# A change to a kernel

A Trainium2 kernel in raw Bass. Each change is traced through the code before it is run; then its result is given, and at the end why.

## The inputs

The reference program's inputs, by name, type and shape:

~~~text
x: float32 [4, 256, 128]
itok_B_0_15: int32 [4]
itok_B_6_14: int32 [4]
L0_cond_down_W: float32 [32, 128]
L0_cond_down_b: float32 [32]
L0_cond_up_W: float32 [128, 32]
L0_cond_up_b: float32 [128]
L0_cond_expert_W: float32 [16, 32, 32]
L0_cond_expert_b: float32 [16, 32]
L0_cond_domain_emb: float32 [16, 32]
L0_cond_ln_gamma: float32 [128]
L0_cond_ln_beta: float32 [128]
L1_cond_ln_g: float32 [128]
L1_cond_ln_b: float32 [128]
L1_cond_subj_emb: float32 [32, 64]
L1_cond_hyp_w1: float32 [64, 128]
L1_cond_hyp_b1: float32 [128]
L1_cond_hyp_w2: float32 [128, 128]
L1_cond_hyp_b2: float32 [128]
L1_cond_sty_w1: float32 [128, 64]
L1_cond_sty_b1: float32 [64]
L1_cond_sty_w2: float32 [64, 256]
L1_cond_sty_b2: float32 [256]
L1_cond_router_w: float32 [128, 8]
L1_cond_exp_w1: float32 [8, 128, 512]
L1_cond_exp_b1: float32 [8, 512]
L1_cond_exp_w2: float32 [8, 512, 128]
L1_cond_exp_b2: float32 [8, 128]
~~~

## The kernel

This version passes the check below. Parts that the changes do not touch are left out, as marked.

~~~python
from contextlib import ExitStack
import numpy as np
import concourse.bass as bass
from concourse import mybir
F32 = mybir.dt.float32
F32R = mybir.dt.float32r
BF16 = mybir.dt.bfloat16
I32 = mybir.dt.int32
ALU = mybir.AluOpType
ACT = mybir.ActivationFunctionType
AX = mybir.AxisListType.X
P = 128
B, S, D = 4, 256, 128
N = B * S
T = S // P
J = B * T
HALVES = 2
HN = N // HALVES
HB = B // HALVES
HJ = J // HALVES
A, DOMAINS = 32, 16
E, FF = 8, 512
FC = FF // P
SUBJ, SE, SH, SC = 32, 64, 128, 64
UNITS = HALVES * FC
RING = 4
LEAD = 3
PRE_ORDER = [(0, 0), (1, 0), (0, 1), (1, 1), (2, 0), (2, 1)]
WARM_LOAD, WARM_NORM = 10, (5, 6, 3, 2)
FEATURE_ROOT = 4
PRE_BLOCKS, PRE_UNITS = len(PRE_ORDER), len(PRE_ORDER) * FC
BLOCKS = PRE_ORDER + [(e, h) for e in range(3, E) for h in range(HALVES)]
N_BLOCKS, N_UNITS = len(BLOCKS), len(BLOCKS) * FC
W_RING = 6
POOL_UNITS = ()
LN_EPS, IN_EPS = 1e-5, 1e-8
C_B1, C_B2 = 0, E * UNITS
C_LNG, C_LNB, C_HB1, C_HB2, C_SB1, C_SBG, C_SBB, C_DB = range(C_B2 + E, C_B2 + E + 8)
COLS = C_DB + 1
AUG = A + 1
GROUPS = A + 2
SLOT = 64
def kind_of(q):
    if q in POOL_UNITS:
        return "pool"
    if q >= 12 and q % FC == FC - 1:
        return "mixed"
    return "psum"
def units_of(q, *kinds):
    return sum(kind_of(i) in kinds for i in range(q + 1))
class Packed:
    def __init__(self, **widths):
        self.at, self.width = {}, 0
        for name, width in widths.items():
            self.at[name] = (self.width, self.width + width)
            self.width += width
    def of(self, tile, name, rows=P):
        a, b = self.at[name]
        return tile[0:rows, a:b]
EARLY = Packed(down=A, cols=COLS, up=D, up_b=D)
STYLE = Packed(subj=SE, hyp1=SH, hyp2=SH, sty1=SC, sty2=2 * D, router=E)
class Count:
    def __init__(self):
        self.n = 0
    def add(self, k=1):
        self.n += k
        return k
def adapter_moe(nc, xT, ids, tables, early, style, ln_row, w_all, out):
    ctx = ExitStack()
    with ctx:
        def sb(name, shape, dt=F32):
            return ctx.enter_context(nc.sbuf_tensor(name, shape, dt))
        def sem(name):
            return ctx.enter_context(nc.semaphore(name))
# ... lines 75 to 131 left out
        gate_all = sb("gate_all", [P, E, N])
        w_raw = sb("w_raw", [P, E, 2 * FF])
        w_high = sb("w_high", [P, W_RING, 2 * FF], F32R)
        w_low = sb("w_low", [P, W_RING, 2 * FF], F32R)
# ... lines 136 to 142 left out
        out_sb = z
        scratch = nc.dram_tensor("gate_scratch", [E, N], F32, kind="Internal").ap()
        bank = [ctx.enter_context(nc.psum_tensor(f"bank{i}", [P, 512], F32)) for i in range(8)]
        hid_ps = bank[0:RING]
        y_ps = bank[4:6]
        misc = bank[6:8]
        sum_last = [misc[1], bank[0]]
        sum_ps = [bank[i][:, 0:T * D].rearrange("p (t d) -> p t d", d=D) for i in (0, 1, 6, 7)]
        down_ps = bank[2:4]
        up_eff_ps = bank[4][:, 0:HALVES * D]
        zT_ps = [bank[i][:, 0:S] for i in (4, 5, 6, 7)]
        se_ps, hyp1_ps, hyp2_ps, sty1_ps, gam_ps, bet_ps = (
            bank[5][0:r, c:c + B] for r, c in ((SE, 0), (SH, 8), (SH, 16), (SC, 24), (P, 32), (P, 40)))
        logit_ps = misc[0][:, S:S + J * E].rearrange("p (j e) -> p j e", e=E)
        cols = EARLY.of(early_sb, "cols")
        def col(c, rows=P):
            return cols[0:rows, c:c + 1]
        x_loaded = [sem(f"x_loaded{h}") for h in range(HALVES)]
        ids_loaded, tables_loaded, early_loaded = sem("ids_loaded"), sem("tables_loaded"), sem("early_loaded")
        style_loaded, ln0_loaded = sem("style_loaded"), sem("ln0_loaded")
        w_loaded = [sem("w0_loaded"), sem("w1_loaded"), sem("w_loaded")]
        pool_steps = sem("pool_steps")
        busy_ready = sem("busy_ready")
        ident_ready, masks_ready, ones_ready = sem("ident_ready"), sem("masks_ready"), sem("ones_ready")
        vec_steps = sem("vec_steps")
        onehots_ready = sem("onehots_ready")
        w_diag_ready, up_eff_in_psum, up_eff_ready = sem("w_diag_ready"), sem("up_eff_in_psum"), sem("up_eff_ready")
        down_in_psum, gelu_ready, sum_in_psum = sem("down_in_psum"), sem("gelu_ready"), sem("sum_in_psum")
        style_in_psum, style_ready = sem("style_in_psum"), sem("style_ready")
        gamma_beta_ready = sem("gamma_beta_ready")
        soft_in, soft_exp, soft_ln = sem("soft_in"), sem("soft_exp"), sem("soft_ln")
        centred, sum_taken = sem("centred"), sem("sum_taken")
        var_ready, std_ready = sem("var_ready"), sem("std_ready")
        z_affine, z_ready, zT_in_psum = sem("z_affine"), sem("z_ready"), sem("zT_in_psum")
        z_odd_ready = sem("z_odd_ready")
        scale_ready, affine_ready, h_ready = sem("scale_ready"), sem("affine_ready"), sem("h_ready")
        h_even_rounded, h_odd_rounded, h_odd_full = sem("h_even_rounded"), sem("h_odd_rounded"), sem("h_odd_full")
        logits_in_psum, logits_shifted, exps_ready = sem("logits_in_psum"), sem("logits_shifted"), sem("exps_ready")
        gates_ready, gates_T_in_psum, gates_T_ready = sem("gates_ready"), sem("gates_T_in_psum"), sem("gates_T_ready")
        gates_stored = sem("gates_stored")
        gate_loaded = [sem(f"gate{e}_loaded") for e in range(5)]
        w_high_ready, w_low_ready = sem("w_high_ready"), sem("w_low_ready")
        w_high_loaded = [sem(f"w_high{e}_loaded") for e in range(E)]
        hid_in_psum = sem("hid_in_psum")
        relu_steps = sem("relu_steps")
# ... lines 188 to 190 left out
        y_taken, y_added = sem("y_taken"), sem("y_added")
        y_gated_ready, first_added = sem("y_gated_ready"), sem("first_added")
        eps_ready = sem("eps_ready")
        yT_in_psum, out_ready, out_stored = sem("yT_in_psum"), sem("out_ready"), sem("out_stored")
        out_dram = out.rearrange("b (t p) d -> p (b t) d", p=P)
        block = ctx.enter_context(nc.Block())
        def quarter(q):
            return slice(q * 256, (q + 1) * 256)
        def relu_high(q):
            return relu_both(q) - (kind_of(q) == "psum")
        def relu_both(q):
            return 2 * units_of(q, "pool", "psum") + units_of(q, "mixed")
        def low_ready(q):
            if kind_of(q) == "pool":
                return low_pool, units_of(q, "pool")
            return low_vector, units_of(q, "psum", "mixed")
        def b1_col(q):
            e, h = BLOCKS[q // FC]
            return C_B1 + e * UNITS + h * FC + q % FC
        def b2_col(k):
            return col(C_B2 + BLOCKS[k][0])
        @block.sync
        def _(sp):
            sp.dma_start(ids_i[:, :], ids).then_inc(ids_loaded, 16)
            sp.dma_start(xT_sb[:, 0:HN], xT[:, 0:HN]).then_inc(x_loaded[0], 16)
            sp.dma_start(style_sb[:, :], style).then_inc(style_loaded, 16)
            sp.dma_start(ln0_sb[:, :, :], ln_row.rearrange("a b d -> a (b d)")[0, :].partition_broadcast(P)
                         ).then_inc(ln0_loaded, 16)
            for e in range(2):
                sp.dma_start(w_raw[:, e, :], w_all[:, e, :]).then_inc(w_loaded[e], 16)
            sp.wait_ge(w_high_loaded[1], 16)
            sp.dma_start(w_raw[:, 2:E, :], w_all[:, 2:E, :]).then_inc(w_loaded[2], 16)
            sp.wait_ge(gates_T_ready, 1)
            sp.dma_start(scratch.rearrange("e (j p) -> (e j) p", p=P), gates_T[:, :]).then_inc(gates_stored, 16)
            sp.wait_ge(gates_stored, 16)
            for first, end in ((3, 4), (0, 1), (1, 2), (2, 3), (4, E)):
                sp.dma_start(gate_all[:, first:end, :],
                             scratch[first:end, :].rearrange("e n -> (e n)").partition_broadcast(P)
                             ).then_inc(gate_loaded[first], 16)
            for b, samples in ((0, HB), (HB, 1), (HB + 1, 1)):
                sp.wait_ge(out_ready, b + samples)
                js = slice(b * T, (b + samples) * T)
                sp.dma_start(out_dram[:, js, :], out_sb[:, js, :]).then_inc(out_stored, 16)
            sp.wait_ge(out_stored, 16 * 3)
        @block.gpsimd
        def _(pool):
            steps = Count()
            def split_low(e, q):
                pool.wait_ge(w_loaded[min(e, 2)], 16)
                if e == 0:
                    pool.wait_ge(w_high_ready, q + 1)
                else:
                    pool.wait_ge(w_high_loaded[e], 16)
                nc.gpsimd.tensor_tensor(w_low[:, e % W_RING, quarter(q)], w_raw[:, e, quarter(q)],
                                        w_high[:, e % W_RING, quarter(q)].bitcast(F32), ALU.subtract
                                        ).then_inc(w_low_ready, 1)
            def add_block(k):
                h = BLOCKS[k][1]
                pool.wait_ge(y_taken, k + 1)
                if k - PRE_BLOCKS >= HALVES:
                    pool.wait_ge(y_added, k - PRE_BLOCKS - 1)
                nc.gpsimd.tensor_tensor(y_sum[:, h, :], y_sum[:, h, :], y_part[:, h, :], ALU.add).then_inc(y_added, 1)
            nc.gpsimd.memset(ident[:, :], 0.0).then_inc(pool_steps, steps.add())
            nc.gpsimd.iota(domain_no[:, :], pattern=[[1, DOMAINS]], base=0, channel_multiplier=0,
                           allow_small_or_imprecise_dtypes=True).then_inc(masks_ready, 1)
            pool.wait_ge(pool_steps, steps.n)
            nc.gpsimd.affine_select(out=ident[:, :], in_=ident[:, :], compare_op=ALU.not_equal, fill=1.0,
                                    base=0, pattern=[[-1, P]], channel_multiplier=1).then_inc(ident_ready, 1)
            nc.gpsimd.iota(lane[:, :], pattern=[[0, 1]], base=0, channel_multiplier=1,
# ... lines 260 to 268 left out
            nc.gpsimd.iota(rank[:, :], pattern=[[-1, E]], base=E, channel_multiplier=0,
                           allow_small_or_imprecise_dtypes=True).then_inc(masks_ready, 1)
            def split_hidden(q):
                slot = q % RING
                pool.wait_ge(relu_steps, relu_both(q))
                nc.gpsimd.tensor_tensor(hid_low[:, slot, :], hid_full[:, slot, :], hid_high[:, slot, :].bitcast(F32),
                                        ALU.subtract).then_inc(low_pool, 1)
            def gate_block(k):
                e, h = PRE_ORDER[k]
                pool.wait_ge(gate_loaded[e], 16)
                pool.wait_ge(y_taken, k + 1)
                gate = gate_all[:, e, h * HN:(h + 1) * HN]
                if e == 0:
                    nc.gpsimd.tensor_tensor(y_sum[:, h, :], y_raw[:, k, :], gate, ALU.mult).then_inc(first_added, 1)
                else:
                    pool.wait_ge(first_added, k)
                    nc.gpsimd.tensor_tensor(y_gated[:, :], y_raw[:, k, :], gate, ALU.mult).then_inc(y_gated_ready, 1)
            def add_gated(k):
                e, h = PRE_ORDER[k]
                pool.wait_ge(first_added, k)
                pool.wait_ge(y_gated_ready, sum(i > 0 for i, _ in PRE_ORDER[:k + 1]))
                nc.gpsimd.tensor_tensor(y_sum[:, h, :], y_sum[:, h, :], y_gated[:, :], ALU.add).then_inc(first_added, 1)
            def normalise(b):
                pool.wait_ge(z_affine, b + 1)
                for j in range(b * T, (b + 1) * T):
                    nc.gpsimd.tensor_scalar(z[:, j, :], x1[:, j, :], rstd[:, 1, j:j + 1], z_shift[:, j:j + 1],
                                            ALU.mult, ALU.add).then_inc(z_ready, 1)
            def load_high(e):
                if e >= W_RING:
                    pool.wait_ge(down_done, FC * (1 + max(k for k, (i, _) in enumerate(BLOCKS) if i == e - W_RING)))
                pool.dma_start(w_high[:, e % W_RING, :], w_all[:, e, :]).then_inc(w_high_loaded[e], 16)
            def split_lows(e, quarters=range(4)):
                for q in quarters:
                    split_low(e, q)
            pool.wait_ge(early_loaded, 16)
            load_high(1)
            split_lows(0)
            normalise(0)
            split_lows(1, (0, 1))
            load_high(2)
            load_high(3)
            pool.wait_ge(affine_ready, HB)
            split_lows(1, (2, 3))
            load_high(4)
            load_high(5)
            normalise(2)
            for q in POOL_UNITS:
                split_hidden(q)
            pool.wait_ge(affine_ready, B)
            split_lows(2)
            split_lows(3)
            load_high(6)
            load_high(7)
            gate_block(0)
            gate_block(1)
            add_gated(1)
            split_lows(4, (0, 1))
            gate_block(2)
            split_lows(4, (2, 3))
            gate_block(3)
            add_gated(3)
            pool.wait_ge(first_added, 4)
            add_block(6)
            split_lows(5, (0, 1))
            add_block(7)
            split_lows(5, (2, 3))
            gate_block(4)
            add_block(8)
            split_lows(6, (0, 1))
            pool.wait_ge(y_added, 3)
            add_gated(4)
            add_block(9)
            split_lows(6, (2, 3))
            gate_block(5)
            pool.wait_ge(first_added, 5)
            add_block(10)
            pool.wait_ge(y_added, 4)
            add_gated(5)
            split_lows(7)
            pool.wait_ge(first_added, 6)
            for k in range(11, N_BLOCKS - 1):
                add_block(k)
        @block.scalar
        def _(act):
            ac = nc.scalar.activation
            act.dma_start(tables_sb[:, :, :], tables).then_inc(tables_loaded, 16)
            act.dma_start(early_sb[:, :], early).then_inc(early_loaded, 16)
            act.dma_start(xT_sb[:, HN:N], xT[:, HN:N]).then_inc(x_loaded[1], 16)
            nc.scalar.preload_act_table(ACT.Gelu)
            act.wait_ge(early_loaded, 16)
            for b in range(B):
                rows = slice((b % HB) * SLOT, (b % HB) * SLOT + A)
                act.wait_ge(down_in_psum, b + 1)
                ac(hidden[rows, b // HB, :], down_ps[b // HB][rows, 0:S], ACT.Gelu,
                   bias=cols[rows, C_DB:C_DB + 1]).then_inc(gelu_ready, 1)
            nc.scalar.preload_act_table(ACT.Sqrt)
            roots = Count()
            def root(dst, src, scale, bias):
                roots.add()
                act.wait_ge(var_ready, roots.n)
                ac(dst, src, ACT.Sqrt, scale=scale, bias=bias).then_inc(std_ready, 1)
            def token_root(k, js):
                root(std[:, k, js], mv[:, k, js, 1], 1.0, eps[:, 0:1])
            def feature_root(h):
                bs = slice(h * HB, (h + 1) * HB)
                root(t_std[:, bs], t_mv[:, bs, 1], g2[:, 0:1], eps[:, 1:2])
            def tiles(b, n=1):
                return slice(b * T, (b + n) * T)
            def softplus():
                nc.scalar.preload_act_table_set("natural_log_exp_and_others")
                act.wait_ge(soft_in, 1)
                ac(soft[:, 1, :], soft[:, 0, :], ACT.Exp).then_inc(soft_exp, 1)
                act.wait_ge(soft_exp, 1)
                ac(soft[:, 2, :], soft[:, 1, :], ACT.Ln, bias=1.0).then_inc(soft_ln, 1)
                nc.scalar.preload_act_table(ACT.Sqrt)
            def round_h(h):
                b = h * HB
                act.wait_ge(scale_ready, h + 1)
                act.wait_ge(affine_ready, b + 1)
                ac(h_high[:, b, :], zT_ps[b], ACT.Identity, bias=shift_T[:, b:b + 1],
                   scale=scale_T[:, b:b + 1]).then_inc(h_even_rounded, 1)
                b += 1
                act.wait_ge(h_odd_rounded, h + 1)
                ac(h_full[:, b, :], zT_ps[b], ACT.Identity, bias=shift_T[:, b:b + 1],
                   scale=scale_T[:, b:b + 1]).then_inc(h_odd_full, 1)
            def round_first_weights():
                act.wait_ge(w_loaded[0], 16)
                for q in range(4):
                    ac(w_high[:, 0, quarter(q)], w_raw[:, 0, quarter(q)], ACT.Copy).then_inc(w_high_ready, 1)
            def relu_unit(q, between=lambda: None):
                slot = q % RING
                bias = col(b1_col(q))
                act.wait_ge(hid_in_psum, q + 1)
                if kind_of(q) == "pool":
                    ac(hid_full[:, slot, :], hid_ps[slot][:, :], ACT.Relu, bias=bias).then_inc(relu_steps, 1)
                    between()
                    ac(hid_high[:, slot, :], hid_ps[slot][:, :], ACT.Relu, bias=bias).then_inc(relu_steps, 1)
                else:
                    ac(hid_high[:, slot, :], hid_ps[slot][:, :], ACT.Relu, bias=bias).then_inc(relu_steps, 1)
                    between()
                    if kind_of(q) == "psum":
                        ac(hid_ps[slot][:, :], hid_ps[slot][:, :], ACT.Relu, bias=bias).then_inc(relu_steps, 1)
            act.wait_ge(eps_ready, 1)
            token_root(0, tiles(0, 2))
            round_first_weights()
            act.wait_ge(style_in_psum, 4)
            ac(sty1_T[:, :], sty1_ps, ACT.Relu, bias=col(C_SB1, SC)).then_inc(style_ready, 1)
            act.wait_ge(style_in_psum, 6)
            ac(gamma_raw[:, :], gam_ps, ACT.Identity, bias=col(C_SBG)).then_inc(gamma_beta_ready, 1)
            ac(beta_T[:, :], bet_ps, ACT.Identity, bias=col(C_SBB)).then_inc(gamma_beta_ready, 1)
            token_root(1, tiles(0))
            token_root(1, tiles(1))
            softplus()
            feature_root(0)
            round_h(0)
            token_root(0, tiles(2, 2))
            relu_unit(0)
            relu_unit(1, between=lambda: token_root(1, tiles(2)))
            relu_unit(2, between=lambda: token_root(1, tiles(3)))
            relu_unit(3)
            relu_unit(4)
            feature_root(1)
            relu_unit(5)
            round_h(1)
            for q in range(6, 11):
                relu_unit(q)
                if q == 8:
                    nc.scalar.preload_act_table(ACT.Exp)
            act.wait_ge(logits_shifted, 1)
            ac(gt[:, 1, :, :], gt[:, 0, :, :], ACT.Exp).then_inc(exps_ready, 1)
            for q in range(11, N_UNITS):
                relu_unit(q)
                if q == 18:
                    act.wait_ge(gates_T_in_psum, 1)
                    ac(gates_T[:, :], misc[1][0:E * J, 0:P], ACT.Copy).then_inc(gates_T_ready, 1)
        @block.tensor
        def _(pe):
            mm = nc.tensor.matmul
            def down(b):
                if b % HB == 0:
                    pe.wait_ge(x_loaded[b // HB], 16)
                row = (b % HB) * SLOT
                mm(down_ps[b // HB][row:row + A, 0:S], EARLY.of(early_sb, "down"), xT_sb[:, b * S:(b + 1) * S],
                   start=True, stop=True, tile_position=(0, row)).then_inc(down_in_psum, 1)
            def residual(b):
                for t in range(T):
                    mm(sum_ps[b][:, t, :], xT_sb[:, (b * T + t) * P:(b * T + t + 1) * P], ident[:, :],
                       start=(t == 0), stop=False, skip_group_check=True)
            def up(b):
                pe.wait_ge(gelu_ready, b + 1)
                row = (b % HB) * SLOT
                for t in range(T):
                    last = mm(sum_ps[b][:, t, :], hidden[row:row + AUG, b // HB, t * P:(t + 1) * P],
                              up_eff[row:row + AUG, b // HB, :], start=False, stop=True, skip_group_check=True)
                last.then_inc(sum_in_psum, 1)
            def transpose_z(b):
                if b % HB == HB - 1:
                    pe.wait_ge(z_odd_ready, b // HB + 1)
                else:
                    pe.wait_ge(z_ready, T * (b // HB + 1))
                for t in range(T):
                    last = nc.tensor.transpose(zT_ps[b][:, t * P:(t + 1) * P], z[:, b * T + t, :], ident[:, :])
                last.then_inc(zT_in_psum, 1)
            def router(h):
                for j in range(h * HJ, (h + 1) * HJ):
                    last = mm(logit_ps[:, j, :], h_full[:, j // T, (j % T) * P:(j % T + 1) * P],
                              STYLE.of(style_sb, "router"), start=True, stop=True, skip_group_check=True)
                last.then_inc(logits_in_psum, 1)
            def high_pair(ps, e, w, moving_high, first):
                mm(ps, w_low[:, e % W_RING, w], moving_high, start=first, stop=False)
                mm(ps, w_high[:, e % W_RING, w], moving_high, start=False, stop=False)
            def half_of(t, h):
                return t[:, h * HB:(h + 1) * HB, :].rearrange("p b s -> p (b s)")
            def first_highs(q):
                e, h = BLOCKS[q // FC]
                c = q % FC
                if c in (0, 2):
                    pe.wait_ge(w_low_ready, 4 * e + c // 2 + 1)
                high_pair(hid_ps[q % RING][:, :], e, slice(c * P, (c + 1) * P), half_of(h_high, h), True)
            def first_low(q):
                e, h = BLOCKS[q // FC]
                c = q % FC
                mm(hid_ps[q % RING][:, :], w_high[:, e % W_RING, c * P:(c + 1) * P], half_of(h_low, h),
                   start=False, stop=True).then_inc(hid_in_psum, 1)
            def first_product(q):
                first_highs(q)
                first_low(q)
            def second_product(q, between=lambda: None):
                k, c, slot = q // FC, q % FC, q % RING
                e = BLOCKS[k][0]
                if c in (0, 2):
                    pe.wait_ge(w_low_ready, 4 * e + 2 + c // 2 + 1)
                pe.wait_ge(relu_steps, relu_high(q))
                if c == 0 and k >= 2:
                    pe.wait_ge(y_taken, k - 1)
                ps, w = y_ps[k % 2][:, :], slice(FF + c * P, FF + (c + 1) * P)
                high_pair(ps, e, w, hid_high[:, slot, :], c == 0)
                between()
                pe.wait_ge(*low_ready(q))
                mm(ps, w_high[:, e % W_RING, w], hid_low[:, slot, :], start=False, stop=c == FC - 1).then_inc(down_done, 1)
            def warm(n, ps, columns=HN):
                for _ in range(n):
                    mm(ps[:, 0:columns], busy[:, :], busy[:, :].unsqueeze(1).broadcast_to([P, columns // P, P]),
                       start=True, stop=True)
# ... lines 513 to 548 left out
            sty2 = STYLE.of(style_sb, "sty2", SC)
            mm(gam_ps, sty2[:, 0:D], sty1_T[:, :], start=True, stop=True).then_inc(style_in_psum, 1)
            mm(bet_ps, sty2[:, D:2 * D], sty1_T[:, :], start=True, stop=True).then_inc(style_in_psum, 1)
            warm(WARM_NORM[0], bank[3])
            transpose_z(0)
            pe.wait_ge(soft_in, 1)
            transpose_z(1)
            warm(WARM_NORM[1], bank[3])
            pe.wait_ge(std_ready, FEATURE_ROOT)
            warm(WARM_NORM[2], bank[3], S)
            pe.wait_ge(affine_ready, HB)
            warm(WARM_NORM[3], bank[3], S)
            pe.wait_ge(h_even_rounded, 1)
            pe.wait_ge(h_odd_rounded, 1)
            for q in range(3):
                first_highs(q)
            pe.wait_ge(h_ready, 1)
            for q in range(3):
                first_low(q)
            first_product(3)
            pe.wait_ge(sum_taken, T * HB + T)
            router(0)
            second_product(0)
            first_product(4)
            second_product(1, between=lambda: transpose_z(2))
            first_product(5)
            transpose_z(3)
            second_product(2)
            for q in range(6, 8):
                first_product(q)
                second_product(q - LEAD)
            def first_highs_8():
                pe.wait_ge(h_even_rounded, HALVES)
                pe.wait_ge(h_odd_rounded, HALVES)
                first_highs(8)
            second_product(8 - LEAD, between=first_highs_8)
            pe.wait_ge(h_ready, HALVES)
            first_low(8)
            router(1)
            for q in range(9, N_UNITS):
                first_product(q)
                if q == 18:
                    pe.wait_ge(gates_ready, 1)
                    nc.tensor.transpose(misc[1][0:E * J, 0:P], gates[:, :, :].rearrange("p e j -> p (e j)"),
                                        ident[:, :]).then_inc(gates_T_in_psum, 1)
                second_product(q - LEAD)
            for q in range(N_UNITS - LEAD, N_UNITS):
                second_product(q)
            pe.wait_ge(gates_T_ready, 1)
            pe.wait_ge(y_added, N_BLOCKS - 1 - PRE_BLOCKS)
            for j in range(HJ):
                last = nc.tensor.transpose(misc[0][:, j * P:(j + 1) * P], y_sum[:, 0, j * P:(j + 1) * P], ident[:, :])
            last.then_inc(yT_in_psum, 1)
            pe.wait_ge(first_added, PRE_BLOCKS)
            for b in range(HB, B):
                for t in range(T):
                    j = (b - HB) * T + t
                    mm(sum_last[b - HB][:, t * P:(t + 1) * P], y_sum[:, 1, j * P:(j + 1) * P], ident[:, :],
                       start=(t == 0), stop=False, skip_group_check=True)
            for b in range(HB, B):
                pe.wait_ge(y_taken, N_BLOCKS - 1 + b - HB + 1)
                for t in range(T):
# ... lines 611 to 615 left out
        def _(ve):
            v = nc.vector
            steps = Count()
            def own():
                ve.wait_ge(vec_steps, steps.n)
# ... lines 621 to 628 left out
            ve.wait_ge(ids_loaded, 16)
            v.tensor_scalar(dom[:, 1:2], ids_i[:, 0:1], 0.0, float(DOMAINS - 1), ALU.max, ALU.min
                            ).then_inc(vec_steps, steps.add())
            v.tensor_scalar(dom[:, 0:1], ids_i[:, 0:1], 0.0, None, ALU.is_ge).then_inc(vec_steps, steps.add())
# ... lines 633 to 658 left out
            own()
            v.tensor_scalar(subj[:, 2, :], subj[:, 1, :], 0.0, float(SUBJ - 1), ALU.max, ALU.min
                            ).then_inc(vec_steps, steps.add())
            own()
# ... lines 663 to 669 left out
            def style_step(k):
                ve.wait_ge(style_in_psum, k + 1)
                if k == 0:
                    v.tensor_copy(se_T[:, :], se_ps).then_inc(style_ready, 1)
                elif k == 1:
                    v.tensor_scalar(hyp1_T[:, :], hyp1_ps, col(C_HB1), 0.0, ALU.add, ALU.max).then_inc(style_ready, 1)
                else:
                    v.tensor_scalar(hyp2_T[:, :], hyp2_ps, col(C_HB2), None, ALU.add).then_inc(style_ready, 1)
            def minus_abs():
                ve.wait_ge(gamma_beta_ready, 2)
                v.scalar_tensor_tensor(soft[:, 0, :], gamma_raw[:, :], -1.0, gamma_raw[:, :], ALU.mult, ALU.min
                                       ).then_inc(soft_in, 1)
            def softplus(k):
# ... lines 683 to 697 left out
            def after(stage):
                ve.wait_ge(vec_steps, mark[stage])
            def ask(key):
                asked.add()
                root_of[key] = asked.n
            def tiles(b, n=1):
                return range(b * T, (b + n) * T)
            def token_stats(k, b, src):
                for j in tiles(b):
                    v.bn_stats(stats[:, k, j, :], src(j)).then_inc(vec_steps, steps.add())
                mark["stats", k, b] = steps.n
            def token_mv(k, b, n=1):
                for i in range(n * T):
                    token_mv_step(k, b, n, i)
            def token_mv_step(k, b, n, i):
                j = b * T + i
                after(("stats", k, j // T))
                last = v.bn_aggr(mv[:, k, j, :], stats[:, k, j, :])
                if i < n * T - 1:
                    last.then_inc(vec_steps, steps.add())
                else:
                    ask(("token", k, b))
                    last.then_inc(var_ready, 1)
            def sum_stats(b):
                ve.wait_ge(sum_in_psum, b + 1)
                token_stats(0, b, lambda j: sum_ps[b][:, j % T, :])
            def sum_rstd(h):
                js = slice(h * HJ, (h + 1) * HJ)
                ve.wait_ge(std_ready, root_of["token", 0, h * HB])
                v.reciprocal(rstd[:, 0, js], std[:, 0, js]).then_inc(vec_steps, steps.add())
                mark["sum_rstd", h] = steps.n
            def centre(b):
                ve.wait_ge(var_ready, root_of["token", 0, b // HB * HB])
                for j in tiles(b):
                    v.scalar_tensor_tensor(sum_ps[b][:, j % T, :], sum_ps[b][:, j % T, :], mv[:, 0, j, 0:1],
                                           ln0_sb[:, 0, :], ALU.subtract, ALU.mult).then_inc(centred, 1)
            def adapter_out(b):
                after(("sum_rstd", b // HB))
                for j in tiles(b):
                    ve.wait_ge(centred, j + 1)
                    v.scalar_tensor_tensor(x1[:, j, :], sum_ps[b][:, j % T, :], rstd[:, 0, j:j + 1], ln0_sb[:, 1, :],
                                           ALU.mult, ALU.add).then_inc(sum_taken, 1)
            def x1_stats(b, between=None):
                ve.wait_ge(sum_taken, (b + 1) * T)
                for j in tiles(b):
                    v.bn_stats(stats[:, 1, j, :], x1[:, j, :]).then_inc(vec_steps, steps.add())
                    if between is not None and j == b * T:
                        between()
                mark["stats", 1, b] = steps.n
            def x1_rstd(b):
                js = slice(b * T, (b + 1) * T)
                ve.wait_ge(std_ready, root_of["token", 1, b])
                v.reciprocal(rstd[:, 1, js], std[:, 1, js]).then_inc(vec_steps, steps.add())
                mark["x1_rstd", b] = steps.n
            def x1_shift(b):
                js = slice(b * T, (b + 1) * T)
                after(("x1_rstd", b))
                v.scalar_tensor_tensor(z_shift[:, js], mv[:, 1, js, 0], -1.0, rstd[:, 1, js], ALU.mult, ALU.mult
                                       ).then_inc(z_affine, 1)
            def feature_stats(b):
                ve.wait_ge(zT_in_psum, b + 1)
                v.bn_stats(t_stats[:, b, :], zT_ps[b]).then_inc(vec_steps, steps.add())
                mark["f_stats", b] = steps.n
            def feature_mv(h):
                for b in range(h * HB, (h + 1) * HB):
                    after(("f_stats", b))
                    last = v.bn_aggr(t_mv[:, b, :], t_stats[:, b, :])
                    if b % HB < HB - 1:
                        last.then_inc(vec_steps, steps.add())
                last.then_inc(var_ready, 1)
                ask(("feature", h))
            def normalise(b):
                ve.wait_ge(z_affine, b + 1)
                for j in tiles(b):
                    last = v.tensor_scalar(z[:, j, :], x1[:, j, :], rstd[:, 1, j:j + 1], z_shift[:, j:j + 1],
                                           ALU.mult, ALU.add)
                    if j % T < T - 1:
                        last.then_inc(vec_steps, steps.add())
                last.then_inc(z_odd_ready, 1)
            def feature_affine(h, between=lambda k: None):
                bs = slice(h * HB, (h + 1) * HB)
                ve.wait_ge(var_ready, root_of["feature", h])
                v.tensor_scalar(t_off[:, bs], t_mv[:, bs, 0], col(C_LNG), col(C_LNB), ALU.mult, ALU.add
                                ).then_inc(vec_steps, steps.add())
                mark["f_mean", h] = steps.n
                between(0)
                after(("f_mean", h))
                v.tensor_scalar(t_off[:, bs], t_off[:, bs], -1.0, col(C_LNB), ALU.mult, ALU.add
                                ).then_inc(vec_steps, steps.add())
                mark["f_off", h] = steps.n
                between(1)
                after(("f_off", h))
                v.tensor_tensor(t_gain[:, bs], t_off[:, bs], gamma_T[:, bs], ALU.mult).then_inc(vec_steps, steps.add())
                mark["f_gain", h] = steps.n
                ve.wait_ge(std_ready, root_of["feature", h])
                v.reciprocal(t_rstd[:, bs], t_std[:, bs]).then_inc(vec_steps, steps.add())
                mark["f_rstd", h] = steps.n
                between(2)
                after(("f_gain", h))
                after(("f_rstd", h))
                v.tensor_tensor(scale_T[:, bs], gamma_g[:, bs], t_rstd[:, bs], ALU.mult).then_inc(scale_ready, 1)
                for b in range(h * HB, (h + 1) * HB):
                    v.scalar_tensor_tensor(shift_T[:, b:b + 1], t_gain[:, b:b + 1], t_rstd[:, b:b + 1],
                                           beta_T[:, b:b + 1], ALU.mult, ALU.add).then_inc(affine_ready, 1)
            def round_h(h):
                b = h * HB + 1
                ve.wait_ge(scale_ready, h + 1)
                ve.wait_ge(affine_ready, (h + 1) * HB)
                v.tensor_scalar(h_high[:, b, :], zT_ps[b], scale_T[:, b:b + 1], shift_T[:, b:b + 1], ALU.mult, ALU.add
                                ).then_inc(h_odd_rounded, 1)
            def full_h(h):
                b = h * HB
                ve.wait_ge(h_even_rounded, h + 1)
                v.tensor_scalar(h_full[:, b, :], zT_ps[b], scale_T[:, b:b + 1], shift_T[:, b:b + 1], ALU.mult, ALU.add
                                ).then_inc(vec_steps, steps.add())
                mark["h_full", h] = steps.n
            def low_h(h):
                after(("h_full", h))
                b = h * HB
                v.tensor_tensor(h_low[:, b, :], h_full[:, b, :], h_high[:, b, :].bitcast(F32), ALU.subtract
                                ).then_inc(vec_steps, steps.add())
                b += 1
                ve.wait_ge(h_odd_full, h + 1)
                ve.wait_ge(h_odd_rounded, h + 1)
                v.tensor_tensor(h_low[:, b, :], h_full[:, b, :], h_high[:, b, :].bitcast(F32), ALU.subtract
                                ).then_inc(h_ready, 1)
            def split_unit(q):
                slot, kind = q % RING, kind_of(q)
                if kind == "pool":
                    return
                low, high, ps = hid_low[:, slot, :], hid_high[:, slot, :], hid_ps[slot][:, :]
                if kind == "psum":
                    ve.wait_ge(relu_steps, relu_both(q))
                    v.tensor_tensor(low, ps, high.bitcast(F32), ALU.subtract).then_inc(low_vector, 1)
                    return
                ve.wait_ge(relu_steps, relu_high(q))
                v.tensor_scalar(ps, ps, col(b1_col(q)), 0.0, ALU.add, ALU.max).then_inc(vector_relu, 1)
                ve.wait_ge(vector_relu, units_of(q, "mixed"))
                v.tensor_tensor(low, ps, high.bitcast(F32), ALU.subtract).then_inc(low_vector, 1)
            def take_pre(k):
                ve.wait_ge(down_done, FC * (k + 1))
                v.tensor_scalar(y_raw[:, k, :], y_ps[k % 2][:, :], b2_col(k), None, ALU.add).then_inc(y_taken, 1)
            def take_block(k):
                e, h = BLOCKS[k]
                ve.wait_ge(down_done, FC * (k + 1))
                if h == 0:
                    ve.wait_ge(gate_loaded[min(e, 4)], 16)
                if k - PRE_BLOCKS >= HALVES:
                    ve.wait_ge(y_added, k - PRE_BLOCKS - 1)
                v.scalar_tensor_tensor(y_part[:, h, :], y_ps[k % 2][:, :], b2_col(k),
                                       gate_all[:, e, h * HN:(h + 1) * HN], ALU.add, ALU.mult).then_inc(y_taken, 1)
# ... lines 849 to 851 left out
            style_step(1)
            token_mv(0, 0, HB)
            style_step(2)
            ve.wait_ge(ln0_loaded, 16)
# ... lines 856 to 858 left out
            centre(1)
            x1_stats(0)
            adapter_out(1)
            token_mv(1, 0)
            x1_stats(1)
            minus_abs()
            token_mv(1, 1)
            x1_rstd(0)
            x1_shift(0)
            x1_rstd(1)
            sum_stats(2)
            x1_shift(1)
            normalise(1)
            sum_stats(3)
            softplus(0)
            feature_stats(0)
            feature_stats(1)
            softplus(1)
            feature_mv(0)
            softplus(2)
            feature_affine(0, between=lambda k: token_mv_step(0, HB, HB, k))
            token_mv_step(0, HB, HB, 3)
            round_h(0)
            full_h(0)
            low_h(0)
            sum_rstd(1)
            centre(2)
            adapter_out(2)
            x1_stats(2)
            centre(3)
            token_mv(1, 2)
            split_unit(0)
            adapter_out(3)
            x1_rstd(2)
            x1_stats(3, between=lambda: x1_shift(2))
            token_mv(1, 3)
            split_unit(1)
            x1_rstd(3)
            x1_shift(3)
            normalise(3)
            split_unit(2)
            feature_stats(2)
            feature_stats(3)
            feature_mv(1)
            split_unit(3)
            split_unit(4)
            feature_affine(1)
            round_h(1)
            full_h(1)
            low_h(1)
            for q in range(5, 8):
                split_unit(q)
            take_pre(0)
            def bc(a):
                return a.unsqueeze(2).broadcast_to([P, J, E])
            rank_b = rank[:, :].unsqueeze(1).broadcast_to([P, J, E])
            def g_shift():
                ve.wait_ge(logits_in_psum, HALVES)
                v.tensor_reduce(gs[:, 0, :], logit_ps, AX, ALU.max).then_inc(vec_steps, steps.add())
                own()
                v.tensor_tensor(gt[:, 0, :, :], logit_ps, bc(gs[:, 0, :]), ALU.subtract).then_inc(logits_shifted, 1)
            def g_first():
                ve.wait_ge(logits_shifted, 1)
                v.scalar_tensor_tensor(gt[:, 2, :, :], gt[:, 0, :, :], 0.0, rank_b, ALU.is_equal, ALU.mult
                                       ).then_inc(vec_steps, steps.add())
                own()
                v.tensor_reduce(gs[:, 1, :], gt[:, 2, :, :], AX, ALU.max).then_inc(vec_steps, steps.add())
                own()
                v.tensor_tensor(gt[:, 3, :, :], rank_b, bc(gs[:, 1, :]), ALU.is_equal).then_inc(vec_steps, steps.add())
            def g_second():
                ve.wait_ge(exps_ready, 1)
                own()
                v.scalar_tensor_tensor(gt[:, 4, :, :], gt[:, 3, :, :], -2.0, gt[:, 1, :, :], ALU.mult, ALU.add
                                       ).then_inc(vec_steps, steps.add())
                v.tensor_reduce(gs[:, 2, :], gt[:, 1, :, :], AX, ALU.max).then_inc(vec_steps, steps.add())
                own()
                v.tensor_reduce(gs[:, 3, :], gt[:, 4, :, :], AX, ALU.max).then_inc(vec_steps, steps.add())
                own()
                v.tensor_tensor(gt[:, 5, :, :], gt[:, 4, :, :], bc(gs[:, 3, :]), ALU.is_equal).then_inc(vec_steps, steps.add())
                v.tensor_tensor(gs[:, 4, :], gs[:, 2, :], gs[:, 3, :], ALU.add).then_inc(vec_steps, steps.add())
                own()
                v.tensor_tensor(gt[:, 5, :, :], gt[:, 5, :, :], rank_b, ALU.mult).then_inc(vec_steps, steps.add())
                v.reciprocal(gs[:, 4, :], gs[:, 4, :]).then_inc(vec_steps, steps.add())
                own()
                v.tensor_reduce(gs[:, 5, :], gt[:, 5, :, :], AX, ALU.max).then_inc(vec_steps, steps.add())
                v.tensor_tensor(gt[:, 6, :, :], gt[:, 1, :, :], bc(gs[:, 4, :]), ALU.mult).then_inc(vec_steps, steps.add())
                own()
                v.tensor_tensor(gt[:, 7, :, :], rank_b, bc(gs[:, 5, :]), ALU.is_equal).then_inc(vec_steps, steps.add())
            def g_gates():
                own()
                v.tensor_tensor(gt[:, 7, :, :], gt[:, 3, :, :], gt[:, 7, :, :], ALU.add).then_inc(vec_steps, steps.add())
                own()
                v.tensor_tensor(gates[:, :, :].rearrange("p e j -> p j e"), gt[:, 6, :, :], gt[:, 7, :, :], ALU.mult
                                ).then_inc(gates_ready, 1)
            g_shift()
            split_unit(8)
            g_first()
            split_unit(9)
            split_unit(10)
            split_unit(11)
            take_pre(1)
            for q in range(12, N_UNITS):
                split_unit(q)
                if q == 12:
                    g_second()
                    g_gates()
                k = q // FC - 1
                if q % FC == 2 and k < PRE_BLOCKS:
                    take_pre(k)
                elif q % FC == 2:
                    take_block(k)
            ve.wait_ge(down_done, N_UNITS)
            ve.wait_ge(y_added, N_BLOCKS - PRE_BLOCKS - 2)
            for b in range(HB, B):
                s = slice((b - HB) * S, (b - HB + 1) * S)
                v.scalar_tensor_tensor(y_part[:, 1, s], y_ps[1][:, s], b2_col(N_BLOCKS - 1),
                                       gate_all[:, E - 1, b * S:(b + 1) * S], ALU.add, ALU.mult).then_inc(y_taken, 1)
            for b, ps in enumerate((misc[0][:, 0:S], misc[0][:, S:2 * S], sum_last[0][:, 0:S], sum_last[1][:, 0:S])):
                ve.wait_ge(yT_in_psum, max(b, 1))
                v.tensor_tensor(out_sb[:, b * T:(b + 1) * T, :], ps.rearrange("p (t d) -> p t d", d=D),
                                x1[:, b * T:(b + 1) * T, :], ALU.add).then_inc(out_ready, 1)
def _padded(a):
    a = np.asarray(a)
    full = np.zeros((P,) + a.shape[1:], a.dtype)
    full[:a.shape[0]] = a
    return full
def _column(a):
    return _padded(np.reshape(a, (-1, 1)))
def _slots(a):
    full = np.zeros((HB, SLOT), np.asarray(a).dtype)
    full[:, :A] = np.asarray(a)
    return full.reshape(P, 1)
def kernel(x, itok_B_0_15, itok_B_6_14, L0_cond_down_W, L0_cond_down_b, L0_cond_up_W, L0_cond_up_b,
# ... lines 992 to 997 left out
    f = {k: np.asarray(v) for k, v in dict(
        down=L0_cond_down_W, up=L0_cond_up_W, expert=L0_cond_expert_W, b1=L1_cond_exp_b1, w1=L1_cond_exp_w1,
        w2=L1_cond_exp_w2).items()}
    b1 = np.repeat(f["b1"].reshape(E, 1, FC, P), HALVES, axis=1).reshape(E * UNITS, P).T
    cols = np.concatenate([b1, np.asarray(L1_cond_exp_b2).T, _column(L1_cond_ln_g),
                           _column(L1_cond_ln_b), _column(L1_cond_hyp_b1), _column(L1_cond_hyp_b2),
# ... lines 1004 to 1007 left out
    early = np.concatenate([f["down"].T, cols, np.tile(f["up"].T, (B, 1)), up_b], axis=1)
    tables = np.concatenate([f["expert"].transpose(1, 2, 0), np.asarray(L0_cond_expert_b).T[:, None, :],
                             np.asarray(L0_cond_domain_emb).T[:, None, :]], axis=1)
    tables = np.tile(tables, (B, 1, 1))
    ids = np.concatenate([np.repeat(np.asarray(itok_B_0_15), A).reshape(P, 1),
                          np.tile(np.asarray(itok_B_6_14), (P, 1))], axis=1)
    style = np.concatenate([_padded(L1_cond_subj_emb), _padded(L1_cond_hyp_w1), np.asarray(L1_cond_hyp_w2),
                            np.asarray(L1_cond_sty_w1), _padded(L1_cond_sty_w2), np.asarray(L1_cond_router_w)], axis=1)
    w_all = np.concatenate([f["w1"].transpose(1, 0, 2),
                            f["w2"].reshape(E, FC, P, D).transpose(2, 0, 1, 3).reshape(P, E, FF)], axis=2)
    arrays = {
        "xT": np.asarray(x).reshape(N, D).T,
        "ids": ids, "tables": tables, "early": early, "style": style,
        "ln_row": np.stack([np.asarray(L0_cond_ln_gamma), np.asarray(L0_cond_ln_beta)]).reshape(1, 2, D),
        "w_all": w_all,
    }
    arrays = {k + "_dram": np.ascontiguousarray(v) for k, v in arrays.items()}
    nc = bacc.Bacc("TRN2", target_bir_lowering=False, num_devices=1)
    args = [nc.dram_tensor(k, v.shape, mybir.dt.from_np(v.dtype), kind="ExternalInput").ap()
            for k, v in arrays.items()]
    args.append(nc.dram_tensor("out_dram", (B, S, D), F32, kind="ExternalOutput").ap())
# ... lines 1029 to 1032 left out
~~~

## The check

Each version is built for the chip and then run in the instruction-level simulator with its race detector on. The run must end, and the outputs must be finite and agree with the reference within bounds. A version can fail by a data race, a semaphore race, a deadlock, NaN or inf, wrong values, a read of memory that it has not written, or a refusal by the build. The simulator fills memory that was never written with NaN and refuses most reads of bytes that still belong to an earlier tile.

## Change 1, to the kernel above

~~~diff
--- before.py
+++ after.py
@@ -25,7 +25,8 @@
 UNITS = HALVES * FC
 RING = 4
 LEAD = 3
-PRE_ORDER = [(0, 0), (1, 0), (0, 1), (1, 1), (2, 0), (2, 1)]
+PRE_ORDER = [(0, 0), (1, 0), (2, 0), (0, 1), (1, 1), (2, 1)]
+SECOND = PRE_ORDER.index((0, 1)) * FC
 WARM_LOAD, WARM_NORM = 10, (5, 6, 3, 2)
 FEATURE_ROOT = 4
 PRE_BLOCKS, PRE_UNITS = len(PRE_ORDER), len(PRE_ORDER) * FC
@@ -160,7 +161,7 @@
         x_loaded = [sem(f"x_loaded{h}") for h in range(HALVES)]
         ids_loaded, tables_loaded, early_loaded = sem("ids_loaded"), sem("tables_loaded"), sem("early_loaded")
         style_loaded, ln0_loaded = sem("style_loaded"), sem("ln0_loaded")
-        w_loaded = [sem("w0_loaded"), sem("w1_loaded"), sem("w_loaded")]
+        w_loaded = [sem(f"w{e}_loaded") for e in range(3)] + [sem("w_loaded")]
         pool_steps = sem("pool_steps")
         busy_ready = sem("busy_ready")
         ident_ready, masks_ready, ones_ready = sem("ident_ready"), sem("masks_ready"), sem("ones_ready")
@@ -219,7 +220,8 @@
             for e in range(2):
                 sp.dma_start(w_raw[:, e, :], w_all[:, e, :]).then_inc(w_loaded[e], 16)
             sp.wait_ge(w_high_loaded[1], 16)
-            sp.dma_start(w_raw[:, 2:E, :], w_all[:, 2:E, :]).then_inc(w_loaded[2], 16)
+            sp.dma_start(w_raw[:, 2, :], w_all[:, 2, :]).then_inc(w_loaded[2], 16)
+            sp.dma_start(w_raw[:, 3:E, :], w_all[:, 3:E, :]).then_inc(w_loaded[3], 16)
             sp.wait_ge(gates_T_ready, 1)
             sp.dma_start(scratch.rearrange("e (j p) -> (e j) p", p=P), gates_T[:, :]).then_inc(gates_stored, 16)
             sp.wait_ge(gates_stored, 16)
@@ -236,7 +238,7 @@
         def _(pool):
             steps = Count()
             def split_low(e, q):
-                pool.wait_ge(w_loaded[min(e, 2)], 16)
+                pool.wait_ge(w_loaded[min(e, 3)], 16)
                 if e == 0:
                     pool.wait_ge(w_high_ready, q + 1)
                 else:
@@ -311,11 +313,10 @@
             split_lows(1, (2, 3))
             load_high(4)
             load_high(5)
+            split_lows(2, (0, 1))
             normalise(2)
-            for q in POOL_UNITS:
-                split_hidden(q)
+            split_lows(2, (2, 3))
             pool.wait_ge(affine_ready, B)
-            split_lows(2)
             split_lows(3)
             load_high(6)
             load_high(7)
@@ -324,9 +325,9 @@
             add_gated(1)
             split_lows(4, (0, 1))
             gate_block(2)
+            add_gated(2)
             split_lows(4, (2, 3))
             gate_block(3)
-            add_gated(3)
             pool.wait_ge(first_added, 4)
             add_block(6)
             split_lows(5, (0, 1))
@@ -337,10 +338,10 @@
             split_lows(6, (0, 1))
             pool.wait_ge(y_added, 3)
             add_gated(4)
+            pool.wait_ge(first_added, 5)
             add_block(9)
             split_lows(6, (2, 3))
             gate_block(5)
-            pool.wait_ge(first_added, 5)
             add_block(10)
             pool.wait_ge(y_added, 4)
             add_gated(5)
@@ -422,23 +423,23 @@
             feature_root(0)
             round_h(0)
             token_root(0, tiles(2, 2))
-            relu_unit(0)
-            relu_unit(1, between=lambda: token_root(1, tiles(2)))
-            relu_unit(2, between=lambda: token_root(1, tiles(3)))
-            relu_unit(3)
-            relu_unit(4)
-            feature_root(1)
-            relu_unit(5)
+            for q in range(10):
+                if q == 4:
+                    token_root(1, tiles(2))
+                    token_root(1, tiles(3))
+                if q == 8:
+                    feature_root(1)
+                relu_unit(q)
             round_h(1)
-            for q in range(6, 11):
+            for q in range(10, 14):
                 relu_unit(q)
-                if q == 8:
+                if q == 11:
                     nc.scalar.preload_act_table(ACT.Exp)
             act.wait_ge(logits_shifted, 1)
             ac(gt[:, 1, :, :], gt[:, 0, :, :], ACT.Exp).then_inc(exps_ready, 1)
-            for q in range(11, N_UNITS):
+            for q in range(14, N_UNITS):
                 relu_unit(q)
-                if q == 18:
+                if q == 20:
                     act.wait_ge(gates_T_in_psum, 1)
                     ac(gates_T[:, :], misc[1][0:E * J, 0:P], ACT.Copy).then_inc(gates_T_ready, 1)
         @block.tensor
@@ -566,28 +567,32 @@
             for q in range(3):
                 first_low(q)
             first_product(3)
+            second_product(0)
+            first_product(4)
+            second_product(1)
+            for q in range(5, 8):
+                first_product(q)
+                second_product(q - LEAD)
             pe.wait_ge(sum_taken, T * HB + T)
             router(0)
-            second_product(0)
-            first_product(4)
-            second_product(1, between=lambda: transpose_z(2))
-            first_product(5)
+            transpose_z(2)
+            first_product(8)
             transpose_z(3)
-            second_product(2)
-            for q in range(6, 8):
+            second_product(5)
+            for q in range(9, SECOND):
                 first_product(q)
                 second_product(q - LEAD)
-            def first_highs_8():
+            def first_of_second_half():
                 pe.wait_ge(h_even_rounded, HALVES)
                 pe.wait_ge(h_odd_rounded, HALVES)
-                first_highs(8)
-            second_product(8 - LEAD, between=first_highs_8)
+                first_highs(SECOND)
+            second_product(SECOND - LEAD, between=first_of_second_half)
             pe.wait_ge(h_ready, HALVES)
-            first_low(8)
+            first_low(SECOND)
             router(1)
-            for q in range(9, N_UNITS):
+            for q in range(SECOND + 1, N_UNITS):
                 first_product(q)
-                if q == 18:
+                if q == 20:
                     pe.wait_ge(gates_ready, 1)
                     nc.tensor.transpose(misc[1][0:E * J, 0:P], gates[:, :, :].rearrange("p e j -> p (e j)"),
                                         ident[:, :]).then_inc(gates_T_in_psum, 1)
@@ -883,32 +888,39 @@
             low_h(0)
             sum_rstd(1)
             centre(2)
+            split_unit(0)
             adapter_out(2)
             x1_stats(2)
+            split_unit(1)
+            token_mv(1, 2)
             centre(3)
-            token_mv(1, 2)
-            split_unit(0)
             adapter_out(3)
+            split_unit(2)
+            x1_stats(3)
+            token_mv(1, 3)
+            split_unit(3)
             x1_rstd(2)
-            x1_stats(3, between=lambda: x1_shift(2))
-            token_mv(1, 3)
-            split_unit(1)
+            x1_shift(2)
             x1_rstd(3)
             x1_shift(3)
             normalise(3)
-            split_unit(2)
+            split_unit(4)
+            split_unit(5)
             feature_stats(2)
             feature_stats(3)
             feature_mv(1)
-            split_unit(3)
-            split_unit(4)
+            split_unit(6)
+            split_unit(7)
             feature_affine(1)
             round_h(1)
+            split_unit(8)
+            take_pre(0)
             full_h(1)
+            split_unit(9)
             low_h(1)
-            for q in range(5, 8):
-                split_unit(q)
-            take_pre(0)
+            split_unit(10)
+            take_pre(1)
+            split_unit(11)
             def bc(a):
                 return a.unsqueeze(2).broadcast_to([P, J, E])
             rank_b = rank[:, :].unsqueeze(1).broadcast_to([P, J, E])
@@ -951,15 +963,11 @@
                 v.tensor_tensor(gates[:, :, :].rearrange("p e j -> p j e"), gt[:, 6, :, :], gt[:, 7, :, :], ALU.mult
                                 ).then_inc(gates_ready, 1)
             g_shift()
-            split_unit(8)
+            split_unit(12)
             g_first()
-            split_unit(9)
-            split_unit(10)
-            split_unit(11)
-            take_pre(1)
-            for q in range(12, N_UNITS):
+            for q in range(13, N_UNITS):
                 split_unit(q)
-                if q == 12:
+                if q == 15:
                     g_second()
                     g_gates()
                 k = q // FC - 1
~~~

### Trace

1. The diff, hunk by hunk.
 - `PRE_ORDER` becomes (0,0),(1,0),(2,0),(0,1),(1,1),(2,1), and `SECOND` = 3*4 = 12.
 - `w_loaded` gains a fourth semaphore, and the SP load of `w_raw[:, 2:E]` splits in two.
 - `split_low` waits on `w_loaded[min(e, 3)]`.
 - Pool: `split_lows(2)` moves around `normalise(2)`, and the empty `POOL_UNITS` loop goes. `add_gated(2)` replaces `add_gated(3)`, and the `first_added` 5 wait moves up before `add_block(9)`.
 - Scalar: roots and relus are re-ordered, `round_h(1)` comes after unit 9, Exp after unit 13, the gate copy after unit 20.
 - PE: `router(0)`, `transpose_z(2)` and `transpose_z(3)` come later, the second half starts at unit 12, the gate transpose is at 20.
 - Vector: splits, statistics and `take_pre(0)`, `take_pre(1)` are interleaved anew, and the gate arithmetic follows unit 15.

2. Weight loads. For e=2 the wait is on `w_loaded[2]`, incremented by the DMA of `w_raw[:, 2, :]`. For e=3..7 it is on `w_loaded[3]`, incremented by the DMA of `3:E`. Each semaphore has one DMA and reaches 16, which the Trainium skill's DMA page gives as the count at which all data has landed. The names w0, w1, w2 and `w_loaded` are distinct.

3. Does the pool keep the `w_low_ready` order? The calls run 0; 1(0,1); 1(2,3); 2(0,1); 2(2,3); 3, so the count still means 4e+quarter+1. `first_product(8)` needs 9, and `second_product(8)` needs 4*2+2+0+1 = 11, supplied after `normalise(2)`.

4. Ring reuse of weights. `load_high(6)` overwrites slot 0; the last e=0 block is now k=3, so its formula gives `down_done` 16. `load_high(7)` waits for 4*(1+4) = 20. Could the pool block there while PE needs the pool? Unit 19's second product runs in the trip q=22. Up to there PE uses e=0,1,2, whose `w_low` is complete, and `gates_ready`, from Vector. Vector needs only `take_pre`, not gates, up to q=22. No cycle; `split_lows(3)` also precedes these loads. `split_low(6, ...)` waits for `w_high_loaded[6]`, so its `w_low` slot is free by the same wait.

5. The pool's sums, by numbers.
 - `gate_block(0)` brings `first_added` to 1; `gate_block(1)` brings `y_gated_ready` to 1; `add_gated(1)` brings `first_added` to 2.
 - `gate_block(2)` waits for 2 before overwriting `y_gated`. `add_gated(2)` waits for `first_added` 2 and `y_gated_ready` 2, giving 3.
 - `gate_block(3)` has e=0,h=1, writes `y_sum` half 1 with no earlier content, giving 4. `pool.wait_ge(first_added, 4)` covers all four before `add_block(6)` and `add_block(7)`.
 - `gate_block(4)` waits for 4, so the old `y_gated` read is over. `add_gated(4)` needs `y_gated_ready` 3 (0,1,1,0,1) and follows `y_added` 3, hence follows block 7's write of half 1. It gives 5.
 - `add_block(9)` touches half 1 as well. The moved `pool.wait_ge(first_added, 5)` orders it behind `add_gated(4)`. `gate_block(5)` then waits for 5 itself.
 - `add_block(10)` is half 0. `add_gated(5)` needs `y_gated_ready` 4 and follows `y_added` 4 (block 9), giving 6; block 11 waits for 6. Every half-1 pair is ordered.

6. Later pool liveness. `take_block(8)` at q=38 needs `y_added` 1, from `add_block(6)`, which needs `y_taken` 7 (q=30). e=4 and e=5 splits come before the adds whose takes need them. Block 9's take at q=42 uses first products of e=5, split before `gate_block(4)`. Block 11's take at q=50 uses e=6, split before `add_block(10)`. No wait turns back.

7. Root pairing. Vector increments `var_ready` for token (1,2), token (1,3), then feature 1. Scalar calls the roots in that order: both tokens at q==4, the feature at q==8. The indices agree.

8. First deadlock suspicion: Vector now does `split_unit(0)` to `(3)` before `x1_rstd(2)`. Units 0..3 need `h_ready` 1, from `low_h(0)`, earlier on Vector. The PE loop through q=7 needs splits 0..4; split 4 needs `normalise(3)`, whose roots come after relu 3. None needs `transpose_z(2)`.

9. Second: `feature_stats(2)` needs PE transposes. PE waits for `sum_taken` 6 (`adapter_out(2)`), z from the pool's `normalise(2)` (`z_affine` 3), and `z_odd_ready` 2 from Vector. All precede it. Between the transposes is `first_product(8)`, slot 0; `second_product(4)` has already consumed that slot. Scalar's `feature_root(1)` waits after relu 7, and first product 7 precedes the transposes.

10. PE units 9..11. `second_product(6)` and `(7)` need splits after `feature_mv(1)`, whose transposes are issued. `second_product(8)` needs `y_taken` 1: `take_pre(0)` needs `down_done` 4, long met. Scalar's `round_h(1)` after relu 9 needs `first_product(9)`, which follows `second_product(5)` and split 5; split 5 is ahead of the statistics. `full_h(1)` then proceeds.

11. PSUM sharing. Bank 6 holds `sum_ps[2]`, `zT_ps[2]` and the logits; `router(0)` stays behind `sum_taken` 6, and `router(1)` behind `h_ready` 2, after the `zT_ps[2]` readers. Banks 4 and 5 become `y_ps` only after `h_ready` 1, hence after the `zT_ps[0]`, `zT_ps[1]` readers. Vector's `take_pre(0)` reads bank 4 while PE is in bank 5; unit 8 waits for `y_taken` 1 and unit 12 for 2. The skill's PSUM page makes a same-bank, same-quadrant overlap an error; these waits leave none.

12. The half boundary. `second_product(9, between=...)` puts `first_highs(12)` in bank 0 after `second_product(8)` waited for `low_vector` 9, so Vector has read unit 8. The `h_even_rounded` and `h_odd_rounded` 2 waits cover `h_high`; `h_ready` 2 covers `h_low` and `h_full`.

13. Gates. Exp waits for `logits_shifted`: `g_shift` follows split 11 and `router(1)`. Relus 12 and 13 need only later PE first products. `g_second` after split 15 follows Exp. At q=20 PE waits for `gates_ready`, and its earlier `second_product(16)` needs split 16, after `g_gates`. `take_pre(1)` is explicit and k=2 comes at q=14, so `y_taken` stays in block order. Bank 7 is free.

14. Kernel and softplus are partly left out, and nothing is assumed of them. No fault was found. The riskiest access is `add_block(9)` on `y_sum` half 1 beside `add_gated(4)`; `pool.wait_ge(first_added, 5)` closes it. The forecast is a pass, with a residual doubt over long cross-engine waits.

Verdict before the run: it passes the check (chance of passing: 87 in 100).

### Result

The version passed the check. It also gave the right result on a Trainium2 chip.

## Why change 1 passed

A near version failed with a data race:

~~~text
PsumBankConflict: PSUM bank conflict (core 0): PE WRITE(bank6) and the earlier DVE READ(bank6) both use PSUM bank 6, partitions 0-31, and nothing orders them: the earlier instruction is DVE instruction #115 and engine PE is only synchronized with DVE instructions through #114.
Prior Instruction I-1442 : DVE BNStats wait:S[zT_in_psum]>=3 out=[dt.float32@t_stats_set+12:[[24, 128], [1, 6]]] in=[dt.float32@bank6_set:[[512, 128], [1, 256]]]  update:S[vec_steps]++1
[cut]
~~~

From that version to this one:

~~~diff
--- before.py
+++ after.py
@@ -574,10 +574,10 @@
                 first_product(q)
                 second_product(q - LEAD)
+            pe.wait_ge(sum_taken, T * HB + T)
+            router(0)
             transpose_z(2)
             first_product(8)
             transpose_z(3)
             second_product(5)
-            pe.wait_ge(sum_taken, T * HB + T)
-            router(0)
             for q in range(9, SECOND):
                 first_product(q)
~~~

The place that could most easily have broken is bank 6, which holds `sum_ps[2]`, `zT_ps[2]` and, through `misc[0]`, `logit_ps`. `router(0)` writes it from PE, and Vector's `feature_stats(2)` reads `zT_ps[2]` there after `transpose_z(2)`.

In this version `pe.wait_ge(sum_taken, T * HB + T)` and `router(0)` stand directly before `transpose_z(2)`. The wait for 6 orders `router(0)` behind `adapter_out(2)`, the last reader of `sum_ps[2]`. PE then issues the transposes, so the BNStats, which waits for `zT_in_psum` 3, starts only after PE's earlier writes.

In the near version `router(0)` came after `transpose_z(2)`, `transpose_z(3)` and `second_product(5)`. The BNStats released by `zT_in_psum` 3 could then read bank 6 while PE wrote it. `sum_taken` 6 does not cover that read, and the split that `second_product(5)` waits for precedes `feature_stats(2)` on Vector. The message fits: PE was synchronized through DVE #114 and the read is #115. The message as printed does not name the PE instruction, but `router(0)` is the only PE write to bank 6 that the diff moves.

The deciding rule, that a PE write and a Vector read of one bank and quadrant need an order, comes from the message and from the Trainium skill's PSUM page.

The trace in hindsight. Step 11 decided it, but thinly: it says `router(0)` "stays behind `sum_taken` 6" and closes the bank with "these waits leave none". That wait covers the old `sum_ps[2]` readers; the later `zT_ps[2]` reader is kept off by `router(0)` being issued before `transpose_z(2)`, which step 11 does not state. Step 9 lists what PE waits for without naming that order as protection.

Step 14 ranks `add_block(9)` as riskiest; the near version's failure was in bank 6.

The pass settles the doubt over long cross-engine waits for the simulator, and the chip result was right.

To carry over. When a change moves PE writes to a PSUM bank that several tensors share, check for each write both the old readers its wait covers and the new readers that PE's own earlier instructions have already released.
